# Pacing of the expert-weight prefetch ring: weight loads on the sync queue are released by a new count of issued result scatters

A Trainium2 kernel in raw Bass, reviewed for correctness before it was run.

## The reference

~~~python
import numpy as np
import jax
import jax.numpy as jnp
def _softmax(x, axis=-1):
    return jax.nn.softmax(x, axis=axis)
def _gelu(x):
    return jax.nn.gelu(x, approximate=True)
def _silu(x):
    return jax.nn.silu(x)
def _sigmoid(x):
    return jax.nn.sigmoid(x)
def _layernorm(x, axis=-1, eps=1e-05):
    m = jnp.mean(x, axis=axis, keepdims=True)
    v = jnp.var(x, axis=axis, keepdims=True)
    return (x - m) / jnp.sqrt(v + eps)
def _scatter_add(tgt, idx, src, axis=0):
    return tgt.at[idx].add(src)
def _segment_sum(src, seg, n):
    return jax.ops.segment_sum(src, seg, n)
kernel_name = 'mk_decoder_preln_d1_seqx_r4_af5c03'
def setup_inputs(seed: int=0):
    np.random.seed(seed)
    _w = jnp.asarray
    def _rec_inputs():
        import jax
        import jax.numpy as jnp
        _rk = jax.random.key(seed)
        x = 0.0003765 + 1 * jax.random.normal(jax.random.fold_in(_rk, 1), (8, 256, 512), jnp.float32)
        _lenS = 256 - jax.random.randint(jax.random.fold_in(_rk, 7), (8,), 0, max(1, 256 // 4) + 1, jnp.int32)
        _lenS2 = 256 - jax.random.randint(jax.random.fold_in(_rk, 8), (8,), 0, max(1, 256 // 4) + 1, jnp.int32)
        _ctx_2048P = jax.random.normal(jax.random.fold_in(_rk, 11), (8, 16, 512), jnp.float32)
        _ctx_2048c = jax.random.dirichlet(jax.random.fold_in(_rk, 511), 0.3 * jnp.ones((16,), jnp.float32), (8, 256))
        _ctx_2048t = jnp.einsum('bsk,bkd->bsd', _ctx_2048c, _ctx_2048P)
        _ctx_2048t = _ctx_2048t * jax.lax.rsqrt(jnp.mean(jnp.square(_ctx_2048t)) + 1e-12) * 0.953939
        ctx_2048 = -0.000292821 + 1.00034 * (_ctx_2048t + 0.3 * jax.random.normal(jax.random.fold_in(_rk, 611), (8, 256, 512), jnp.float32))
        return (x, ctx_2048)
    x, ctx_2048 = _rec_inputs()
    def _L0_attn_setup():
        import jax, jax.numpy as jnp
        import numpy as np
        B, S, DIM = (2, 512, 512)
        H, KVH = (16, 8)
        HD = DIM // H
        WIN = 128
        GLOB = 64
        NEG = -1000000000.0
        def _alibi_slopes(n):
            cp2 = 2.0 ** jnp.floor(jnp.log2(jnp.float32(n)))
            base = 2.0 ** (-2.0 ** (-(jnp.log2(cp2) - 3.0)))
            powers = jnp.arange(1, 1 + n, dtype=jnp.float32)
            return jnp.power(base, powers)
        def _rope_tables(head_dim, seq_len, dtype=jnp.float32, base=10000.0):
            half = head_dim // 2
            freqs = 1.0 / base ** (jnp.arange(0, half, dtype=dtype) / half)
            t = jnp.arange(seq_len, dtype=dtype)
            f = jnp.outer(t, freqs)
            return (jnp.sin(f)[None, None], jnp.cos(f)[None, None])
        def _rotary(x, sin, cos):
            x1, x2 = jnp.split(x, 2, axis=-1)
            return jnp.concatenate([x1 * cos - x2 * sin, x1 * sin + x2 * cos], axis=-1)
        def _window_mask(seq_len):
            i = jnp.arange(seq_len)[:, None]
            j = jnp.arange(seq_len)[None, :]
            m = jnp.where(jnp.abs(i - j) <= WIN // 2, 0.0, NEG)
            m = jnp.where((i < GLOB) | (j < GLOB), 0.0, m)
            return m
        key = jax.random.key(seed)
        k1, k2, k3, k4 = jax.random.split(key, 4)
        x = jax.random.normal(k1, (B, S, DIM), dtype=jnp.float32)
        Wq = jax.random.normal(k2, (DIM, DIM), dtype=jnp.float32) * 0.02
        Wkv = jax.random.normal(k3, (DIM, 2 * KVH * HD), dtype=jnp.float32) * 0.02
        Wo = jax.random.normal(k4, (DIM, DIM), dtype=jnp.float32) * 0.02
        bo = jnp.zeros((DIM,), dtype=jnp.float32)
        return {'x': x, 'Wq': Wq, 'Wkv': Wkv, 'Wo': Wo, 'bo': bo}
    _L0_attn_all = _L0_attn_setup()
    _L0_attn_in = {k: v for k, v in _L0_attn_all.items() if k in ('Wq', 'Wkv', 'Wo', 'bo')}
    del _L0_attn_all
    def _L0_xattn_setup():
        import jax, jax.numpy as jnp
        import numpy as np
        key = jax.random.key(seed)
        k1, k2, k3, k4, k5 = jax.random.split(key, 5)
        B, D_MODEL, L = (2, 256, 512)
        HEAD_DIM = 8
        H = D_MODEL // HEAD_DIM
        return {'k': jax.random.normal(k1, (B, D_MODEL, L), dtype=jnp.float32), 'v': jax.random.normal(k2, (B, D_MODEL, L), dtype=jnp.float32), 'q': jax.random.normal(k3, (B, D_MODEL, L), dtype=jnp.float32), 'ssm_kernel': jax.random.normal(k4, (H, L), dtype=jnp.float32), 'D': jax.random.normal(k5, (H,), dtype=jnp.float32), 'head_dim': HEAD_DIM}
    _L0_xattn_all = _L0_xattn_setup()
    _L0_xattn_in = {k: v for k, v in _L0_xattn_all.items() if k in ('ssm_kernel', 'D')}
    del _L0_xattn_all
    def _L0_ffn_setup():
        import jax, jax.numpy as jnp
        import numpy as np
        E = 64
        K = 6
        NG = 8
        TKG = 4
        SCALE = 2.5
        CAP = 128
        def _router(x, gate_w, e_bias):
            logits = x.astype(jnp.float32) @ gate_w.T
            scores = jax.nn.sigmoid(logits)
            sc = scores + e_bias[None, :]
            T = x.shape[0]
            gs = sc.reshape(T, NG, E // NG)
            grp_score = jax.lax.top_k(gs, 2)[0].sum(-1)
            _, gidx = jax.lax.top_k(grp_score, TKG)
            gmask = jax.nn.one_hot(gidx, NG, dtype=sc.dtype).sum(1)
            emask = jnp.repeat(gmask, E // NG, axis=1)
            masked = jnp.where(emask > 0, sc, -jnp.inf)
            _, idx = jax.lax.top_k(masked, K)
            w = jnp.take_along_axis(scores, idx, axis=1)
            w = w / (w.sum(-1, keepdims=True) + 1e-20) * SCALE
            return (idx, w)
        def _relu2(h):
            return jnp.square(jax.nn.relu(h))
        def _moe(x, idx, w, w1, w2):
            T, D = x.shape
            e_flat = idx.reshape(-1)
            tok = jnp.repeat(jnp.arange(T), K)
            oh = jax.nn.one_hot(e_flat, E, dtype=jnp.float32)
            pos = jnp.cumsum(oh, axis=0) - oh
            pos = (pos * oh).sum(-1).astype(jnp.int32)
            keep = pos < CAP
            slot = jnp.where(keep, pos, CAP)
            xd = jnp.zeros((E, CAP + 1, D), x.dtype).at[e_flat, slot].set(x[tok])
            h = _relu2(jnp.einsum('ecd,eid->eci', xd, w1))
            yd = jnp.einsum('eci,edi->ecd', h, w2)
            gate = w.reshape(-1)[:, None] * keep[:, None].astype(x.dtype)
            y_assign = yd[e_flat, slot] * gate
            return jnp.zeros((T, D), x.dtype).at[tok].add(y_assign)
        key = jax.random.key(seed)
        ks = jax.random.split(key, 6)
        D, I, SH, T = (512, 256, 1024, 512)
        x = jax.random.normal(ks[0], (1, T, D), jnp.float32)
        gate_w = jax.random.normal(ks[1], (E, D), jnp.float32) * D ** (-0.5)
        e_bias = jnp.zeros((E,), jnp.float32)
        w1 = jax.random.normal(ks[2], (E, I, D), jnp.float32) * D ** (-0.5)
        w2 = jax.random.normal(ks[3], (E, D, I), jnp.float32) * I ** (-0.5)
        su = jax.random.normal(ks[4], (SH, D), jnp.float32) * D ** (-0.5)
        sd = jax.random.normal(ks[5], (D, SH), jnp.float32) * SH ** (-0.5)
        return {'hidden_states': x, 'gate_w': gate_w, 'e_bias': e_bias, 'w1': w1, 'w2': w2, 'shared_up_w': su, 'shared_down_w': sd}
    _L0_ffn_all = _L0_ffn_setup()
    _L0_ffn_in = {k: v for k, v in _L0_ffn_all.items() if k in ('gate_w', 'e_bias', 'w1', 'w2', 'shared_up_w', 'shared_down_w')}
    del _L0_ffn_all
    return {'x': x, 'ctx_2048': ctx_2048, 'L0_attn_Wq': _L0_attn_in['Wq'], 'L0_attn_Wkv': _L0_attn_in['Wkv'], 'L0_attn_Wo': _L0_attn_in['Wo'], 'L0_attn_bo': _L0_attn_in['bo'], 'L0_xattn_ssm_kernel': _L0_xattn_in['ssm_kernel'], 'L0_xattn_D': _L0_xattn_in['D'], 'L0_ffn_gate_w': _L0_ffn_in['gate_w'], 'L0_ffn_e_bias': _L0_ffn_in['e_bias'], 'L0_ffn_w1': _L0_ffn_in['w1'], 'L0_ffn_w2': _L0_ffn_in['w2'], 'L0_ffn_shared_up_w': _L0_ffn_in['shared_up_w'], 'L0_ffn_shared_down_w': _L0_ffn_in['shared_down_w']}
def reference(x, ctx_2048, L0_attn_Wq, L0_attn_Wkv, L0_attn_Wo, L0_attn_bo, L0_xattn_ssm_kernel, L0_xattn_D, L0_ffn_gate_w, L0_ffn_e_bias, L0_ffn_w1, L0_ffn_w2, L0_ffn_shared_up_w, L0_ffn_shared_down_w):
    import jax
    import jax.numpy as jnp
    def _L0_attn_ref(x, Wq, Wkv, Wo, bo):
        import jax, jax.numpy as jnp
        import numpy as np
        B, S, DIM = (2, 512, 512)
        H, KVH = (16, 8)
        HD = DIM // H
        WIN = 128
        GLOB = 64
        NEG = -1000000000.0
        def _alibi_slopes(n):
            cp2 = 2.0 ** jnp.floor(jnp.log2(jnp.float32(n)))
            base = 2.0 ** (-2.0 ** (-(jnp.log2(cp2) - 3.0)))
            powers = jnp.arange(1, 1 + n, dtype=jnp.float32)
            return jnp.power(base, powers)
        def _rope_tables(head_dim, seq_len, dtype=jnp.float32, base=10000.0):
            half = head_dim // 2
            freqs = 1.0 / base ** (jnp.arange(0, half, dtype=dtype) / half)
            t = jnp.arange(seq_len, dtype=dtype)
            f = jnp.outer(t, freqs)
            return (jnp.sin(f)[None, None], jnp.cos(f)[None, None])
        def _rotary(x, sin, cos):
            x1, x2 = jnp.split(x, 2, axis=-1)
            return jnp.concatenate([x1 * cos - x2 * sin, x1 * sin + x2 * cos], axis=-1)
        def _window_mask(seq_len):
            i = jnp.arange(seq_len)[:, None]
            j = jnp.arange(seq_len)[None, :]
            m = jnp.where(jnp.abs(i - j) <= WIN // 2, 0.0, NEG)
            m = jnp.where((i < GLOB) | (j < GLOB), 0.0, m)
            return m
        b, s, dim = x.shape
        complexity = jax.nn.sigmoid(jnp.sum(jnp.abs(x), axis=-1, keepdims=True))
        q = jnp.dot(x * complexity, Wq)
        kv = jnp.dot(x, Wkv)
        k, v = jnp.split(kv, 2, axis=-1)
        q = q.reshape(b, s, H, HD).transpose(0, 2, 1, 3)
        k = k.reshape(b, s, KVH, HD).transpose(0, 2, 1, 3)
        v = v.reshape(b, s, KVH, HD).transpose(0, 2, 1, 3)
        sin, cos = _rope_tables(HD, s, dtype=x.dtype)
        q = _rotary(q, sin, cos)
        k = _rotary(k, sin, cos)
        r = H // KVH
        k = jnp.repeat(k, r, axis=1)
        v = jnp.repeat(v, r, axis=1)
        scale = 1.0 / jnp.sqrt(jnp.float32(HD)).astype(x.dtype)
        qk = jnp.einsum('bhid,bhjd->bhij', q, k) * scale
        slopes = _alibi_slopes(H)
        pos = jnp.arange(s)
        dist = -jnp.abs(pos[:, None] - pos[None, :]).astype(jnp.float32)
        qk = qk + slopes[:, None, None] * dist
        m = _window_mask(s)
        qk = jnp.where(m != 0.0, qk, NEG)
        attn = jax.nn.softmax(qk, axis=-1)
        out = jnp.einsum('bhij,bhjd->bhid', attn, v)
        out = out.transpose(0, 2, 1, 3).reshape(b, s, dim)
        out = jnp.dot(out, Wo) + bo
        return out
    def _L0_xattn_ref(k, v, q, ssm_kernel, D, head_dim):
        import jax, jax.numpy as jnp
        import numpy as np
        B, HD, L = k.shape
        H = HD // head_dim
        fft_size = 2 * L
        k_ = k.reshape(B, H, head_dim, L)
        v_ = v.reshape(B, H, head_dim, L)
        q_ = q.reshape(B, H, head_dim, L)
        kv = jnp.einsum('bhil,bhjl->bijhl', k_, v_)
        kv_f = jnp.fft.rfft(kv, n=fft_size)
        kernel_f = jnp.fft.rfft(ssm_kernel, n=fft_size)
        y = jnp.fft.irfft(kv_f * kernel_f, n=fft_size)[..., :L]
        out = y + kv * D[None, None, None, :, None]
        out = jnp.einsum('bijhl,bhil->bjhl', out, q_)
        out = jnp.transpose(out, (0, 2, 1, 3)).reshape(B, H * head_dim, L)
        return out.astype(k.dtype)
    def _L0_ffn_ref(hidden_states, gate_w, e_bias, w1, w2, shared_up_w, shared_down_w):
        import jax, jax.numpy as jnp
        import numpy as np
        E = 64
        K = 6
        NG = 8
        TKG = 4
        SCALE = 2.5
        CAP = 128
        def _router(x, gate_w, e_bias):
            logits = x.astype(jnp.float32) @ gate_w.T
            scores = jax.nn.sigmoid(logits)
            sc = scores + e_bias[None, :]
            T = x.shape[0]
            gs = sc.reshape(T, NG, E // NG)
            grp_score = jax.lax.top_k(gs, 2)[0].sum(-1)
            _, gidx = jax.lax.top_k(grp_score, TKG)
            gmask = jax.nn.one_hot(gidx, NG, dtype=sc.dtype).sum(1)
            emask = jnp.repeat(gmask, E // NG, axis=1)
            masked = jnp.where(emask > 0, sc, -jnp.inf)
            _, idx = jax.lax.top_k(masked, K)
            w = jnp.take_along_axis(scores, idx, axis=1)
            w = w / (w.sum(-1, keepdims=True) + 1e-20) * SCALE
            return (idx, w)
        def _relu2(h):
            return jnp.square(jax.nn.relu(h))
        def _moe(x, idx, w, w1, w2):
            T, D = x.shape
            e_flat = idx.reshape(-1)
            tok = jnp.repeat(jnp.arange(T), K)
            oh = jax.nn.one_hot(e_flat, E, dtype=jnp.float32)
            pos = jnp.cumsum(oh, axis=0) - oh
            pos = (pos * oh).sum(-1).astype(jnp.int32)
            keep = pos < CAP
            slot = jnp.where(keep, pos, CAP)
            xd = jnp.zeros((E, CAP + 1, D), x.dtype).at[e_flat, slot].set(x[tok])
            h = _relu2(jnp.einsum('ecd,eid->eci', xd, w1))
            yd = jnp.einsum('eci,edi->ecd', h, w2)
            gate = w.reshape(-1)[:, None] * keep[:, None].astype(x.dtype)
            y_assign = yd[e_flat, slot] * gate
            return jnp.zeros((T, D), x.dtype).at[tok].add(y_assign)
        orig = hidden_states.shape
        x = hidden_states.reshape(-1, orig[-1])
        idx, wts = _router(x, gate_w, e_bias)
        shared = _relu2(x @ shared_up_w.T) @ shared_down_w.T
        routed = _moe(x, idx, wts.astype(x.dtype), w1, w2)
        return (shared + routed).reshape(orig)
    x = x + _L0_attn_ref(_layernorm(x, axis=-1), L0_attn_Wq, L0_attn_Wkv, L0_attn_Wo, L0_attn_bo)
    x = x + _L0_xattn_ref(ctx_2048, ctx_2048, _layernorm(x, axis=-1), L0_xattn_ssm_kernel, L0_xattn_D, 8)
    x = x + _L0_ffn_ref(_layernorm(x, axis=-1), L0_ffn_gate_w, L0_ffn_e_bias, L0_ffn_w1, L0_ffn_w2, L0_ffn_shared_up_w, L0_ffn_shared_down_w)
    return x
_drawn_inputs = setup_inputs
def setup_inputs(seed=0):
    import zlib
    import numpy as np
    out = dict(_drawn_inputs(seed))
    spreads = {'L0_attn_bo': (0.0, 0.1), 'L0_ffn_e_bias': (0.0, 0.495)}
    factors = {'L0_attn_Wq': 7.068,
     'L0_ffn_gate_w': 3.627,
     'L0_ffn_w1': 3.752,
     'L0_ffn_w2': 3.428,
     'L0_ffn_shared_up_w': 2.808}
    for name, (base, spread) in spreads.items():
        noise = np.random.default_rng([zlib.crc32(name.encode()), seed]).standard_normal(out[name].shape)
        drawn = base * np.exp(spread * noise) if base else spread * noise
        out[name] = jnp.asarray(drawn.astype(out[name].dtype))
    for name, factor in factors.items():
        out[name] = (out[name] * factor).astype(out[name].dtype)
    return out
~~~

## The kernel before

This version passed the check below.

Parts that the change does not touch are left out, as marked.

~~~python
import numpy as np
from contextlib import ExitStack
import concourse.bass as bass
from concourse import mybir
P = 128
B, S, D = 8, 256, 512
T = B * S
NT = T // P
DC = D // P
H, KVH, HD = 16, 8, 32
NEG = -1e9
WIN, GLOB = 128, 64
PAIRS = B // 2
QK = D + D // 2
QB = 3
SH, SD = 32, 8
NPAIR = 36
E, K, NG, TKG, CAP, I = 64, 6, 8, 4, 128, 256
SHD = 1024
ROWS = T + P
XW = D + E
EPS = 1e-5
TILES3 = list(range(1, NT, 2)) + list(range(0, NT, 2))
NBANK = 8
class Fills:
    def __init__(self, before, names, times=1):
        self.before, self.at, per = list(before), {}, [0] * NBANK
        for name, bank in names:
            assert name not in self.at, name
            self.at[name] = (bank, per[bank])
            per[bank] += 1
        self.per = per
        self.after = [a + times * b for a, b in zip(before, per)]
    def bank(self, name):
        return self.at[name][0]
    def free(self, name, i=0):
        bank, n = self.at[name]
        return (self.before[bank] + n + 1) + i * self.per[bank]
    def drained(self, name, i=0):
        return self.free(name, i) + 1
    def all_drained(self, bank):
        return self.after[bank] + 1
    def filled(self, name, i=0):
        bank, n = self.at[name]
        return (self.before[bank] + n + 1) + i * self.per[bank]
def program(nc, a, out):
    f32, u32 = mybir.dt.float32, mybir.dt.uint32
    ALU, ACT, AX = mybir.AluOpType, mybir.ActivationFunctionType, mybir.AxisListType
    V, G, A, TE = nc.vector, nc.gpsimd, nc.scalar, nc.tensor
    ds = bass.ds
    toep = nc.dram_tensor("toeplitz_rows", (SH, P + D), f32, kind="Internal").ap()
    xrows = nc.dram_tensor("token_rows", (ROWS, XW), f32, kind="Internal").ap()
    ctx = ExitStack()
    with ctx:
        def sb(name, shape, dt=f32):
            return ctx.enter_context(nc.sbuf_tensor(name, shape, dt))
        def sem(name):
            return ctx.enter_context(nc.semaphore(name))
        X = sb("residual", [P, NT, D])
        QT2 = sb("features_T", [P, DC, T])
        x3T = QT2
        ident = sb("ident", [P, P])
        stats1 = sb("stats1", [P, 4, 6])
        meanvar1 = sb("meanvar1", [P, 4, 2])
        rstd1 = sb("rstd1", [P, 4])
        stats = sb("stats", [P, NT, 6])
        meanvar = sb("meanvar", [P, NT, 2])
        rstd = sb("rstd", [P, NT])
        minus_half = sb("minus_half", [P, NT])
        zeros = sb("zeros", [P, D])
        kpad = sb("padded_kernels", [SH, P + D])
        dcol = sb("skip_gain", [SH, 1])
        idxU = sb("slot_rows_u32", [P, E + 8], u32)
        idxg = sb("gather_rows", [P, 8], u32)
        idxs = sb("scatter_rows", [P, 2], u32)
        idxt = sb("tile_scatter_rows", [P, 1], u32)
        tile_rows = sb("tile_rows", [P, NT // 2])
        AREA = 34400
        arena = sb("arena", [P, AREA])
        place = [0]
        def carve(shape, at=None, rows=P):
            n = int(np.prod(shape))
            if at is not None:
                place[0] = at
            v = arena[0:rows, place[0]:place[0] + n]
            place[0] += n
            assert place[0] <= AREA, place[0]
            if len(shape) > 1:
                names = "abcde"[:len(shape)]
                v = v.rearrange(f"p ({' '.join(names)}) -> p {' '.join(names)}",
                                **{c: s for c, s in zip(names, shape)})
            return v
        wq = carve([DC, D], at=0)
        wkv = carve([DC, D])
        wo = carve([DC, D])
        bo = carve([D])
        rope = carve([2, 2, HD])
        bias = carve([KVH, QB, P])
        xln = carve([4, D])
        xl2 = xln
        xlnT = carve([DC, 4, P])
        by_cos = carve([3, QK])
        roped = carve([3, QK])
        qT = carve([3, 2, 4, 64])
        vlo = carve([2, D // 2])
        vkey = carve([2, QB, D // 2])
        prob = carve([2, KVH, QB, P])
        pT = carve([KVH, QB, P])
        negmax = carve([2, KVH, QB])
        rowsum = carve([2, KVH, QB])
        rinv = carve([2, KVH, QB])
        inv_s = carve([64])
        asum = carve([4])
        edec = carve([4])
        cgate = carve([3])
        spare = QT2[:].rearrange("p c t -> p (c t)")
        kT = spare[:, 0:4 * 192].rearrange("p (b c t) -> p b c t", b=2, c=2)
        by_sin = spare[:, 3072:3072 + 3 * QK].rearrange("p (m d) -> p m d", m=3)
        oT = carve([2, 4, S])
        NTR = 4
        tring = carve([NTR, D], at=0)
        cring = carve([NTR, DC * B, 12])
        O2 = carve([DC, B, S])
        kvb = carve([NTR, DC * B, NPAIR], at=11904)
        qx = carve([NTR, DC * B, 12])
        prodb = carve([2, DC * B, 8, 8])
        halfsum = carve([2, 2 * B, 8, 4])
        assert place[0] <= 25088
        oeven = carve([NT // 2, D], at=11904)
        NW = 4
        wring = carve([NW, 2048], at=16896)
        suT = carve([DC, SHD])
        sdT = carve([SHD // P, D])
        gwT = carve([DC, E])
        ebias = carve([E])
        tri = carve([64])
        NX = 4
        x3 = carve([NX, D], at=0)
        W = carve([NT, E], at=9216)
        t1 = carve([NT, E])
        t2 = carve([NT, E])
        t3 = carve([NT, E])
        t4 = carve([NT, E])
        t5 = carve([NT, E])
        g1 = carve([NT, 8])
        g2 = carve([NT, 8])
        m8 = carve([NT, 8])
        cnt = carve([NT])
        assert place[0] <= 16896, place[0]
        sel = carve([NT // 2, 2, E], at=8192)
        rev = carve([T // 2], at=12288)
        key = carve([T // 2])
        best = carve([2 * CAP])
        kvals = carve([P], rows=E)
        empty = carve([P], rows=E)
        idxf = carve([P], rows=E)
        slotno = carve([P], rows=E)
        hid = carve([2, SHD // P, D], at=0)
        UE = 8
        xg = carve([UE, XW], at=8192)
        xgT = carve([2, DC, P])
        hrel = carve([2, 2, P])
        hsq = carve([2, 2, P])
        ysb = carve([2, D])
        ytile = carve([D], at=0)
        htile = carve([SHD // P, P])
        ps = ctx.enter_context(nc.psum_tensor("ps", [P, NBANK, 512], f32))
        full = [sem(f"bank{k}_filled") for k in range(NBANK)]
        empt = [sem(f"bank{k}_drained") for k in range(NBANK)]
        w_loaded = sem("attention_weights_loaded")
        tables_loaded = sem("rope_bias_wo_loaded")
        x_loaded = sem("x_loaded")
        consts_ready = sem("consts_ready")
        small_loaded = sem("small_loaded")
        pad_ready = sem("padded_kernels_ready")
        toep_written = sem("toeplitz_written")
        zero_written = sem("zero_rows_written")
        stats_ready = sem("ln1_stats_ready")
        rstd_ready = sem("ln1_rstd_ready")
        xln_ready = sem("xln_ready")
        bo_added = sem("bo_added")
        asum_ready = sem("asum_ready")
        edec_ready = sem("edec_ready")
        rope_ready = sem("rope_ready")
        max_ready = sem("row_max_ready")
        inverse_ready = sem("inverse_row_sums_ready")
        exp_ready = sem("exponentials_ready")
        prob_ready = sem("prob_ready")
        stats2_ready = sem("ln2_stats_ready")
        rstd2_ready = sem("ln2_rstd_ready")
        xl2_ready = sem("xl2_ready")
        head_loaded = [sem(f"head_slot{k}_loaded") for k in range(NTR)]
        kv_ready = sem("kv_products_ready")
        qx_ready = sem("q_cyclic_ready")
        ffnw_loaded = sem("ffn_weights_loaded")
        conv_filled = [sem(f"head_slot{k}_multiplied") for k in range(NTR)]
        conv_used = [sem(f"head_slot{k}_products_taken") for k in range(NTR)]
        half_ready = sem("head_half_sums_ready")
        conv_done = sem("heads_convolved")
        even_added = sem("even_tiles_added")
        stats3_ready = sem("ln3_stats_ready")
        rstd3_ready = sem("ln3_rstd_ready")
        x3_ready = [sem(f"x3_slot{k}_ready") for k in range(NX)]
        x3_written = [sem(f"x3_slot{k}_written") for k in range(NX)]
        score_ready = sem("exp_logits_ready")
        sel_ready = sem("selection_ready")
        rev_ready = sem("token_keys_ready")
        gates_ready = sem("gates_ready")
        gates_written = sem("gates_written")
        idxf_ready = sem("slot_tokens_ready")
        idx_ready = sem("slot_rows_ready")
        hid_ready = sem("shared_hidden_ready")
        wexp_loaded = [sem(f"expert_weights_slot{k}_loaded") for k in range(NW)]
        xg_loaded = [sem(f"gathered_slot{k}_loaded") for k in range(UE)]
        y_filled = [sem(f"expert_out_slot{k}_filled") for k in range(UE)]
        y_ready = [sem(f"expert_rows{k}_ready") for k in range(2)]
        hsq_ready = sem("expert_hidden_ready")
        htile_ready = sem("shared_tile_hidden_ready")
        tile_ready = sem("shared_tile_ready")
        added = sem("rows_added_to_the_result")
        scatter_landed = sem("scatter_landed")
        out_written = sem("result_rows_begun")
        names = []
        turn = [0]
        def rot(*fills):
            for f in fills:
                names.append((f, turn[0] % NBANK))
                turn[0] += 1
        def scores(b, c):
            rot(*[("s", b, c, g) for g in range(4)])
        def prepared_fills(part):
            rot(*{"xT": [("xT", u) for u in range(4)],
                  "qk": [(f, m) for m in range(3) for f in "qk"],
                  "kqT": [(f, m) for m in range(3) for f in ("kT", "qT")]}[part])
        def pair_fills(more):
            scores(0, 0)
            scores(0, 1)
            rot(("vhi",), ("vlo",))
            rot(*[("pT", 0, 0, q) for q in range(QB)])
            scores(1, 0)
            if more:
                prepared_fills("xT")
            rot(*[("pT", 0, 1, q) for q in range(QB)])
            scores(1, 1)
            if more:
                prepared_fills("qk")
            rot(*[("pv", 0, c) for c in range(2)])
            rot(*[("pT", 1, 0, q) for q in range(QB)])
            rot(*[("pT", 1, 1, q) for q in range(QB)])
            rot(("mean", 0))
            if more:
                prepared_fills("kqT")
            rot(*[("pv", 1, c) for c in range(2)])
            rot(("mean", 1), *[("wo", b, h) for b in range(2) for h in range(2)])
        for part in ("xT", "qk", "kqT"):
            prepared_fills(part)
        FA0 = Fills([0] * NBANK, names)
        names = []
        pair_fills(True)
        FA = Fills(FA0.after, names, PAIRS - 1)
        names = []
        pair_fills(False)
        FA1 = Fills(FA.after, names)
        FQ = Fills(FA1.after, [(("x2T", t), 4 + t % 4) for t in range(NT)])
        names = [(("o", t), 4 * (t % 2) + t // 2 % 4) for t in sorted(range(NT), key=lambda t: t % 2)]
        names += [(("x3T", t), 4 + k % 4) for k, t in enumerate(TILES3)]
        names += [(("logit", 0), 2), (("logit", 1), 3)]
        names += [(("selT", q), 4 + q) for q in range(2)] + [(("idxT",), 7)]
        FC = Fills(FQ.after, names)
        names = []
        for c in range(2):
            names += [(("up", c, j), j % 4) for j in range(SHD // P)]
            names += [(("dn", c, j), 4 + (4 * c + j) % 3) for j in range(4)]
        FS = Fills(FC.after, names)
        FE = Fills(FS.after, [(("xgT", s), s % 2) for s in range(UE)] + [(("h", s), 2 + s % 2) for s in range(UE)]
                   + [(("tile_up", k), 6) for k in range(2)] + [(("tile_dn",), 7)],
                   E // UE)
        block = ctx.enter_context(nc.Block())
        @block.sync
        def _(sp):
            sp.dma_start(X[:, 0:4, :], a["x"][0:4 * P, :].rearrange("(t p) d -> p t d", p=P)).then_inc(x_loaded, 16)
            for s in (*empt, *conv_used, *conv_filled, *y_filled, *y_ready, hsq_ready, tile_ready):
                sp.sem_inc(s, 1)
            sp.sem_inc(scatter_landed, 3)
            sp.sem_inc(conv_done, 2)
            sp.sem_inc(x_loaded, 16)
            sp.wait_ge(tables_loaded, 16 * 4)
            with sp.Fori(1, PAIRS) as i:
                sp.wait_ge(x_loaded, i * 16 + 16)
                sp.dma_start(X[:, ds(i * 4, 4), :],
                             a["x"][ds(i * (4 * P), 4 * P), :].rearrange("(t p) d -> p t d", p=P)).then_inc(x_loaded, 16)
            sp.wait_ge(consts_ready, 1)
            sp.dma_start(out[T:ROWS, :], zeros[:]).then_inc(zero_written, 16)
            sp.dma_start(xrows[T:ROWS, 0:D], zeros[:]).then_inc(zero_written, 16)
            sp.dma_start(xrows[T:ROWS, D:XW], zeros[:, 0:E]).then_inc(zero_written, 16)
            sp.wait_ge(pad_ready, 1)
            sp.dma_start(toep[:], kpad[:]).then_inc(toep_written, 16)
            sp.wait_ge(full[FA1.bank(("vlo",))], FA1.filled(("vlo",)))
            sp.wait_ge(toep_written, 16)
            toep_v = bass.AP(toep.tensor, 1, [[P + D, SH], [1, P], [1, D]])
            with sp.Fori(0, SH // NTR) as i:
                for s in range(NTR):
                    sp.wait_ge(conv_filled[s], i + 1)
                    sp.wait_ge(toep_written, 16)
                    sp.dma_start(tring[:, s:s + 1, :], toep_v[ds(i * NTR + s, 1), :, :].rearrange("h p d -> p h d"))\
                      .then_inc(head_loaded[s], 16)
                    sp.dma_start(cring[:, s, :, :].rearrange("p m i -> p (m i)"),
                                 a["ctxE"][ds((i * NTR + s) * P, P), :]).then_inc(head_loaded[s], 16)
            for k, t in enumerate(TILES3):
                sp.wait_ge(x3_ready[k % NX], k // NX + 1)
                sp.dma_start(xrows[t * P:(t + 1) * P, 0:D], x3[:, k % NX, :]).then_inc(x3_written[k % NX], 16)
            sp.wait_ge(gates_ready, 1)
            sp.dma_start(xrows[0:T, D:XW].rearrange("(t p) c -> p t c", p=P), W).then_inc(gates_written, 16)
            with sp.Fori(0, E // UE) as i:
                for s in range(UE):
                    sp.wait_ge(y_filled[(s - NW) % UE], i + (s // NW + 1))
                    sp.wait_ge(gates_ready, 1)
                    sp.dma_start(wring[:, s % NW, :], a["wexp"][ds((i * UE + s) * P, P), :])\
                      .then_inc(wexp_loaded[s % NW], 16)
            sp.wait_ge(added, 16 * (E + NT // 2))
        @block.gpsimd
        def _(pool):
            G.memset(ident[:], 0.0)
            G.memset(minus_half[:], -0.5)
            G.memset(zeros[:], 0.0)
            G.memset(kpad[:, 0:P], 0.0)
            G.memset(inv_s, 1.0 / S)
            G.iota(tile_rows[:], [[P, NT // 2]], base=T // 2, channel_multiplier=1, allow_small_or_imprecise_dtypes=True)
            G.drain()
            G.affine_select(out=ident[:], in_=ident[:], compare_op=ALU.not_equal, fill=1.0, base=0,
                            pattern=[[-1, P]], channel_multiplier=1).then_inc(consts_ready, 1)
            def ln1_rstd(i):
                pool.wait_ge(stats_ready, i + 1)
                G.tensor_tensor(rstd1[:], rstd1[:], minus_half[:, 0:4], ALU.pow).then_inc(rstd_ready, 1)
            def add_bias(i):
                pool.wait_ge(xln_ready, i * 4 + 4)
                G.tensor_tensor(X[:, ds(i * 4, 4), :], X[:, ds(i * 4, 4), :],
                                bo.unsqueeze(1).broadcast_to((P, 4, D)), ALU.add).then_inc(bo_added, 1)
            def rotate(F, n):
                for m in range(3):
                    for f in "kq":
                        pool.wait_ge(empt[F.bank((f, m))], F.drained((f, m), n))
                    G.tensor_tensor(roped[:, m, :], by_cos[:, m, :], by_sin[:, m, :], ALU.add).then_inc(rope_ready, 1)
            def softmax(b, c, i):
                pool.wait_ge(inverse_ready, i * 4 + (2 * b + c + 1))
                for q in range(QB):
                    e = prob[:, b, 4 * c:4 * c + 4, q, :]
                    G.tensor_tensor(e, e, rinv[:, b, 4 * c:4 * c + 4, q:q + 1].broadcast_to((P, 4, P)), ALU.mult)\
                     .then_inc(prob_ready, 1)
            def attention(F, n, i, more):
                softmax(0, 0, i)
                if more:
                    ln1_rstd(i + 1)
                softmax(0, 1, i)
                softmax(1, 0, i)
                softmax(1, 1, i)
                if more:
                    rotate(F, n)
                    add_bias(i + 1)
            ln1_rstd(0)
            rotate(FA0, 0)
            pool.wait_ge(tables_loaded, 16 * 4)
            add_bias(0)
            pool.wait_ge(small_loaded, 32)
            G.tensor_tensor(kpad[:, P:P + 1], kpad[:, P:P + 1], dcol[:], ALU.add).then_inc(pad_ready, 1)
            with pool.Fori(0, PAIRS - 1) as i:
                attention(FA, i, i, True)
            attention(FA1, 0, PAIRS - 1, False)
            def pair_products(s, i):
                pool.wait_ge(head_loaded[s], i * 32 + 32)
                pool.wait_ge(conv_filled[s], i + 1)
                c = cring[:, s, :, :]
                G.tensor_tensor(kvb[:, s, :, 0:32].rearrange("p m (d i) -> p m d i", d=4),
                                c[:, :, 0:SD].unsqueeze(2).broadcast_to((P, DC * B, 4, SD)),
                                bass.AP(c.tensor, c.offset, [list(c.ap[0]), [12, DC * B], [1, 4], [1, SD]]),
                                ALU.mult)
                G.tensor_tensor(kvb[:, s, :, 32:36], c[:, :, 0:4], c[:, :, 4:8], ALU.mult).then_inc(kv_ready, 1)
            def half_sums(s, i):
                pool.wait_ge(conv_used[s], i + 2)
                pv = prodb[:, s % 2, 2 * B:, :, :].rearrange("p m j k -> p (m j) k")
                G.tensor_tensor(halfsum[:, s % 2].rearrange("p m j k -> p (m j) k"), pv[:, :, 0:4], pv[:, :, 4:8],
                                ALU.add).then_inc(half_ready, 1)
            pair_products(0, 0)
            pair_products(1, 0)
            pool.wait_ge(stats2_ready, 1)
            G.tensor_tensor(rstd[:], rstd[:], minus_half[:], ALU.pow).then_inc(rstd2_ready, 1)
            last = SH // NTR - 1
            with pool.Fori(0, last) as i:
                for s in range(NTR):
                    pair_products((s + 2) % NTR, i + (s + 2) // NTR)
                    half_sums(s, i)
            for s in range(NTR):
                if s < NTR - 2:
                    pair_products(s + 2, last)
                half_sums(s, last)
            for t in range(0, NT, 2):
                pool.wait_ge(empt[FC.bank(("o", t))], FC.drained(("o", t)))
                G.tensor_tensor(X[:, t, :], X[:, t, :], oeven[:, t // 2, :], ALU.add).then_inc(even_added, 1)
            for half in range(2):
                pool.wait_ge(stats3_ready, half + 1)
                r = rstd[:].rearrange("p (k g) -> p g k", g=2)[:, 1 - half, :]
                G.tensor_tensor(r, r, minus_half[:, 0:NT // 2], ALU.pow).then_inc(rstd3_ready, 1)
            pool.wait_ge(sel_ready, 1)
            G.iota(rev, [[-1, T // 2]], base=T // 2, channel_multiplier=0, allow_small_or_imprecise_dtypes=True)
            G.iota(slotno, [[1, P]], base=0, channel_multiplier=0, allow_small_or_imprecise_dtypes=True)\
             .then_inc(rev_ready, 1)
            for c in range(2):
                for j in range(SHD // P):
                    pool.wait_ge(empt[FS.bank(("up", c, j))], FS.drained(("up", c, j)))
                    G.tensor_tensor(hid[:, c % 2, j, :], hid[:, c % 2, j, :], hid[:, c % 2, j, :], ALU.mult)\
                     .then_inc(hid_ready, 1)
            for k in range(NX):
                pool.wait_ge(x3_written[k], 16 * (NT // NX))
            pool.wait_ge(gates_written, 16)
            pool.wait_ge(zero_written, 16 * 3)
            pool.wait_ge(idx_ready, 1)
            def gather(s):
                pool.indirect_dma_start(xg[:, s, :], None, xrows, bass.IndirectOffsetOnAxis(ap=idxg[:, s:s + 1], axis=0))\
                    .then_inc(xg_loaded[s], 16)
            def scatter(s, i, before):
                pool.wait_ge(y_ready[s % 2], i * (UE // 2) + (s // 2 + 2))
                if before is not None:
                    pool.wait_ge(added, before)
                    pool.sem_inc(scatter_landed, 1)
                pool.indirect_dma_start(out, bass.IndirectOffsetOnAxis(ap=idxs[:, s % 2:s % 2 + 1], axis=0),
                                        ysb[:, s % 2, :], None, compute_op=ALU.add).then_inc(added, 16)
            def scatter_tile(i):
                pool.wait_ge(tile_ready, i + 2)
                pool.wait_ge(added, i * (16 * (UE + 1)) + 16 * UE)
                pool.sem_inc(scatter_landed, 1)
                pool.indirect_dma_start(out, bass.IndirectOffsetOnAxis(ap=idxt[:, 0:1], axis=0),
                                        ytile, None, compute_op=ALU.add).then_inc(added, 16)
            last = E // UE - 1
            for s in range(UE):
                gather(s)
            pool.wait_ge(out_written, 16 * 3)
            scatter(0, 0, None)
            with pool.Fori(0, last) as i:
                for s in range(UE):
                    if s == UE - 1:
                        scatter_tile(i)
                    scatter((s + 1) % UE, i + (s + 1) // UE, i * (16 * (UE + 1)) + 16 * (s + 1 + (s + 1) // UE))
                    gather(s)
            for s in range(UE - 1):
                scatter(s + 1, last, last * (16 * (UE + 1)) + 16 * (s + 1))
            scatter_tile(last)
        @block.scalar
        def _(act):
            def load(dst, name, s):
                act.dma_start(dst, a[name]).then_inc(s, 16)
            load(wq, "wq", w_loaded)
            load(wkv, "wkv", w_loaded)
            load(rope, "rope", tables_loaded)
            load(bo, "bo", tables_loaded)
            load(bias, "bias", tables_loaded)
            load(wo, "wo", tables_loaded)
            load(kpad[:, P:], "kern", small_loaded)
            load(dcol[:], "skip", small_loaded)
            def evacuate(fills, name, i, dst, src, scale=None):
                bank = fills.bank(name)
                act.wait_ge(full[bank], fills.filled(name, i))
                kw = {} if scale is None else {"scale": scale}
                A.activation(dst, src, ACT.Copy, **kw).then_inc(empt[bank], 1)
            def quad(bank, rows=P):
                return ps[0:rows, bank, :].rearrange("p (c t) -> p c t", c=4)
            def exps(b, c, i):
                for k in range(4 * c, 4 * c + 4):
                    act.wait_ge(max_ready, i * 16 + (8 * b + k + 1))
                    for q in range(QB):
                        ins = A.activation(prob[:, b, k, q, :], prob[:, b, k, q, :], ACT.Exp,
                                           bias=negmax[:, b, k, q:q + 1], scale=1.0,
                                           accum_out=rowsum[:, b, k, q:q + 1])
                    ins.then_inc(exp_ready, 1)
            def probs_T(F, n, b, c):
                for q in (0, 2):
                    name = ("pT", b, c, q)
                    evacuate(F, name, n, pT[:, 4 * c:4 * c + 4, q, :], quad(F.bank(name)))
            def by_token(o):
                return o.rearrange("p r (q t) -> p r q t", t=64)
            def by_block(bank):
                return ps[:, bank, 0:QB * P].rearrange("p (q r t) -> p r q t", q=QB, r=2)
            def attended(F, n, b):
                name = ("pv", b, 0)
                evacuate(F, name, n, by_token(oT[:, b, 0:2, 64:S]), by_block(F.bank(name)))
            def gate_exps(i):
                act.wait_ge(asum_ready, i + 1)
                A.activation(edec, asum, ACT.Exp, scale=-1.0).then_inc(edec_ready, 1)
            def tokens_T(F, n):
                for u in range(4):
                    name = ("xT", u)
                    src = quad(F.bank(name))
                    if u == 2:
                        act.wait_ge(full[F.bank(name)], F.filled(name, n))
                        A.activation(xlnT[:, :, 1, 64:P], src[:, :, 0:64], ACT.Copy)
                        A.activation(xlnT[:, :, 1, 0:64], src[:, :, 64:P], ACT.Copy).then_inc(empt[F.bank(name)], 1)
                    else:
                        evacuate(F, name, n, xlnT[:, :, {0: 0, 1: 2, 3: 3}[u], :], src)
            def lower_v(F, n):
                bank = F.bank(("vlo",))
                act.wait_ge(full[bank], F.filled(("vlo",), n))
                A.activation(vlo, ps[:, bank, :].rearrange("p (b d) -> p b d", b=2), ACT.Copy)
                for b in range(2):
                    rows = slice(64, P) if b == 0 else slice(0, 64)
                    for q in (1, 2):
                        ins = A.activation(vkey[0:64, b, q, :], ps[rows, bank, b * 256:(b + 1) * 256], ACT.Copy)
                ins.then_inc(empt[bank], 1)
            def qk_T(F, n):
                bank = F.bank(("kT", 0))
                act.wait_ge(full[bank], F.filled(("kT", 0), n))
                A.activation(kT[:, :, :, 0:64], ps[:, bank, 0:2 * P].rearrange("p (c b t) -> p b c t", c=2, b=2),
                             ACT.Copy).then_inc(empt[bank], 1)
                for m in range(3):
                    evacuate(F, ("qT", m), n, qT[:, m, :, :, :].rearrange("p n k t -> p k n t"),
                             quad(F.bank(("qT", m))).rearrange("p k (n t) -> p k n t", n=2))
            def attention(F, n, i, more):
                exps(0, 0, i)
                exps(0, 1, i)
                lower_v(F, n)
                probs_T(F, n, 0, 0)
                if more:
                    tokens_T(F, n)
                probs_T(F, n, 0, 1)
                exps(1, 0, i)
                if more:
                    gate_exps(i + 1)
                exps(1, 1, i)
                attended(F, n, 0)
                probs_T(F, n, 1, 0)
                probs_T(F, n, 1, 1)
                if more:
                    qk_T(F, n)
                attended(F, n, 1)
            tokens_T(FA0, 0)
            gate_exps(0)
            qk_T(FA0, 0)
            with act.Fori(0, PAIRS - 1) as i:
                attention(FA, i, i, True)
            attention(FA1, 0, PAIRS - 1, False)
            for t in range(NT):
                name = ("x2T", t)
                evacuate(FQ, name, 0, QT2[:, :, t * P:(t + 1) * P], quad(FQ.bank(name)))
            load(suT, "suT", ffnw_loaded)
            load(sdT, "sdT", ffnw_loaded)
            load(gwT, "gwT", ffnw_loaded)
            load(ebias, "ebias", ffnw_loaded)
            load(tri, "tri", ffnw_loaded)
            A.drain()
            qv = QT2[:].rearrange("p l (b s) -> p (l b) s", b=B)
            with act.Fori(0, SH // NTR) as i:
                for s in range(NTR):
                    h = i * NTR + s
                    act.wait_ge(conv_used[s], i + 1)
                    A.activation(qx[:, s, :, 0:SD], qv[:, :, ds(h * SD, SD)], ACT.Copy)
                    A.activation(qx[:, s, :, SD:12], qv[:, :, ds(h * SD, 4)], ACT.Copy).then_inc(qx_ready, 1)
            for t in range(0, NT, 2):
                evacuate(FC, ("o", t), 0, oeven[:, t // 2, :], ps[:, FC.bank(("o", t)), :])
            for t in TILES3:
                name = ("x3T", t)
                evacuate(FC, name, 0, x3T[:, :, t * P:(t + 1) * P], quad(FC.bank(name)))
            for k in range(2):
                act.wait_ge(full[2 + k], FC.filled(("logit", k)))
                A.activation(t1[:, 8 * k:8 * k + 8, :], ps[:, 2 + k, :].rearrange("p (t e) -> p t e", e=E),
                             ACT.Exp, scale=-1.0).then_inc(empt[2 + k], 1)
            out_v = out[0:T, :].rearrange("(t p) d -> p t d", p=P)
            act.dma_start(out_v[:, NT // 2:, :], X[:, NT // 2:, :]).then_inc(out_written, 16)
            for k in range(NX):
                act.wait_ge(x3_written[k], 16 * (NT // NX))
            for c in range(2):
                for j in range(SHD // P):
                    bank = FS.bank(("up", c, j))
                    act.wait_ge(full[bank], FS.filled(("up", c, j)))
                    A.activation(hid[:, c % 2, j, :], ps[:, bank, :], ACT.Relu).then_inc(empt[bank], 1)
            for c in range(2):
                act.wait_ge(empt[FS.bank(("dn", c, 3))], FS.drained(("dn", c, 3)))
                act.dma_start(out_v[:, 4 * c:4 * c + 4, :], X[:, 4 * c:4 * c + 4, :]).then_inc(out_written, 16)
            with act.Fori(0, E // UE) as i:
                for s in range(UE):
                    evacuate(FE, ("xgT", s), i, xgT[:, s % 2, :, :], quad(FE.bank(("xgT", s))))
# ... lines 579 to 590 left out
        def _(dve):
# ... lines 592 to 981 left out
            def experts(i, more):
                for s in range(UE):
                    if s < UE - 1:
                        hidden_squared(s + 1, i)
                    elif more:
                        hidden_squared(0, i + 1)
                    dve.wait_ge(y_filled[s], i + 2)
                    dve.wait_ge(scatter_landed, i * (UE + 1) + (s + 2 if s >= 2 else s + 1))
                    dve.wait_ge(xg_loaded[s], i * 16 + 16)
# ... lines 991 to 1009 left out
        def _(pe):
# ... lines 1011 to 1232 left out
            def hidden(s, i):
                pe.wait_ge(empt[FE.bank(("xgT", s))], FE.drained(("xgT", s), i))
                pe.wait_ge(wexp_loaded[s % NW], i * (16 * UE // NW) + (16 * (s // NW) + 16))
                bank = fill(FE, ("h", s), i)
                for j in range(2):
                    ins = product(ps[:, bank, j * P:(j + 1) * P],
                                  [(wring[:, s % NW, c * I + j * P:c * I + (j + 1) * P], xgT[:, s % 2, c, :])
                                   for c in range(DC)])
                ins.then_inc(full[bank], 1)
            def outputs(s, i):
                pe.wait_ge(hsq_ready, i * UE + (s + 2))
                pe.wait_ge(y_ready[s % 2], i * (UE // 2) + (s // 2 + 1))
                product(ps[:, 4 + s % 2, :], [(hsq[:, s % 2, j, :], wring[:, s % NW, DC * I + j * D:DC * I + (j + 1) * D])
                                              for j in range(2)]).then_inc(y_filled[s], 1)
            def tile_part(s, i):
                if s in (0, 2):
# ... lines 1249 to 1282 left out
def constants():
# ... lines 1284 to 1301 left out
    tri = np.tile((np.arange(8)[None, :] < np.arange(8)[:, None]).astype(f).reshape(1, 64), (P, 1))
    return rope, bias, tri
def kernel(x, ctx_2048, L0_attn_Wq, L0_attn_Wkv, L0_attn_Wo, L0_attn_bo, L0_xattn_ssm_kernel, L0_xattn_D,
# ... lines 1305 to 1307 left out
    C = np.ascontiguousarray
# ... lines 1309 to 1329 left out
    aps = {n: nc.dram_tensor(n, v.shape, mybir.dt.from_np(v.dtype), kind="ExternalInput").ap()
           for n, v in arrays.items()}
    out = nc.dram_tensor("out", (ROWS, D), mybir.dt.float32, kind="ExternalOutput").ap()
# ... lines 1333 to 1336 left out
~~~

## The change

The four-slot ring of expert weights used to be refilled as soon as the tensor engine had finished an expert's output product. This version makes each weight load wait until GpSimd has issued the scatter of the expert that last used the slot, so that the large load queues behind the small scatter on the shared DMA engines. A tiny memset placed after each expert scatter in the GpSimd stream increments the new semaphore `scatter_begun`. The semaphore starts with `NW` credits so that the first four loads go out at once.

~~~diff
--- before.py
+++ after.py
@@ -74,8 +74,9 @@
         idxg = sb("gather_rows", [P, 8], u32)
         idxs = sb("scatter_rows", [P, 2], u32)
         idxt = sb("tile_scatter_rows", [P, 1], u32)
         tile_rows = sb("tile_rows", [P, NT // 2])
+        begun_mark = sb("begun_mark", [P, 1])
         AREA = 34400
         arena = sb("arena", [P, AREA])
         place = [0]
         def carve(shape, at=None, rows=P):
@@ -218,8 +219,9 @@
         htile_ready = sem("shared_tile_hidden_ready")
         tile_ready = sem("shared_tile_ready")
         added = sem("rows_added_to_the_result")
         scatter_landed = sem("scatter_landed")
+        scatter_begun = sem("scatter_descriptors_written")
         out_written = sem("result_rows_begun")
         names = []
         turn = [0]
         def rot(*fills):
@@ -281,8 +283,9 @@
             sp.dma_start(X[:, 0:4, :], a["x"][0:4 * P, :].rearrange("(t p) d -> p t d", p=P)).then_inc(x_loaded, 16)
             for s in (*empt, *conv_used, *conv_filled, *y_filled, *y_ready, hsq_ready, tile_ready):
                 sp.sem_inc(s, 1)
             sp.sem_inc(scatter_landed, 3)
+            sp.sem_inc(scatter_begun, NW)
             sp.sem_inc(conv_done, 2)
             sp.sem_inc(x_loaded, 16)
             sp.wait_ge(tables_loaded, 16 * 4)
             with sp.Fori(1, PAIRS) as i:
@@ -312,9 +315,9 @@
             sp.wait_ge(gates_ready, 1)
             sp.dma_start(xrows[0:T, D:XW].rearrange("(t p) c -> p t c", p=P), W).then_inc(gates_written, 16)
             with sp.Fori(0, E // UE) as i:
                 for s in range(UE):
-                    sp.wait_ge(y_filled[(s - NW) % UE], i + (s // NW + 1))
+                    sp.wait_ge(scatter_begun, i * UE + (s + 1))
                     sp.wait_ge(gates_ready, 1)
                     sp.dma_start(wring[:, s % NW, :], a["wexp"][ds((i * UE + s) * P, P), :])\
                       .then_inc(wexp_loaded[s % NW], 16)
             sp.wait_ge(added, 16 * (E + NT // 2))
@@ -423,8 +426,9 @@
                     pool.wait_ge(added, before)
                     pool.sem_inc(scatter_landed, 1)
                 pool.indirect_dma_start(out, bass.IndirectOffsetOnAxis(ap=idxs[:, s % 2:s % 2 + 1], axis=0),
                                         ysb[:, s % 2, :], None, compute_op=ALU.add).then_inc(added, 16)
+                G.memset(begun_mark[:], 0.0).then_inc(scatter_begun, 1)
             def scatter_tile(i):
                 pool.wait_ge(tile_ready, i + 2)
                 pool.wait_ge(added, i * (16 * (UE + 1)) + 16 * UE)
                 pool.sem_inc(scatter_landed, 1)
~~~

## The check

The check is the build for the chip, then a run in the instruction-level simulator with its race detector on. The run must end, and the outputs must be finite and agree with the reference within bounds. The ways it can end:

A. it passes
B. a data race: two accesses to the same memory (SBUF, PSUM or DRAM) that nothing orders, a PSUM bank conflict among them
C. a semaphore race: a wait that different increments can meet, or an increment or clear that is not ordered with a wait and can change what the wait sees
D. deadlock or hang: instructions wait on each other for ever, whether the build finds the cycle, the simulator stops, or the run times out
E. NaN or inf turns up in an output or on the way
F. wrong values: finite, but they differ from the reference by more than the check allows
G. a read of memory that was never written or still holds another tile's data, or an access out of bounds
H. the build refuses the kernel: no space, an operand or instruction that the hardware rules do not allow, or a check of the builder such as low-precision accumulation
I. the chip stops the program with an error

## The review, before the run

**Weight ring `wring`.** SP writes slot `e % 4` for expert `e = i*UE + s`. PE reads it in `hidden` and `outputs`.

The old guard was `y_filled[(s - NW) % UE]`. The new one is `sp.wait_ge(scatter_begun, i * UE + (s + 1))`, that is, a value of at least `e + 1`. With four credits from `sp.sem_inc(scatter_begun, NW)`, this asks for `e - 3` memsets, so scatters 0 to `e - 4` must have been issued.

Scatter `e - 4` sits behind `pool.wait_ge(y_ready[s % 2], ...)`. DVE raises `y_ready` after `dve.wait_ge(y_filled[s], i + 2)`, and PE raises `y_filled` on its output product. The chain PE, DVE, Pool, SP is therefore complete. It covers the earlier `hidden` reads through PE order, so the guard is stronger than the old one.

**Counts.** Pool issues one scatter before the loop, 7 × 8 = 56 inside it and 7 after it, which makes 64 memsets and a final value of 68. The largest wait is 7·8 + 8 = 64, which needs memsets for experts 0 to 59. For expert 4 the wait is 5, which is four credits plus the memset of expert 0. `scatter_tile` adds nothing to this semaphore, and the wait expects nothing from it.

**Semaphore order.** SP's credit precedes its own waits in program order. It also precedes Pool's first memset, because Pool waits for `zero_written` at 48, and those DMAs are issued by SP after the credit. All later increments come from one engine in order, so a given value always means the same scatters. `y_filled` loses its SP waiter but keeps DVE's. `outputs` waits on `y_ready`, so PE cannot run past DVE there.

**`wexp_loaded`.** Loads `e` and `e + 4` share a semaphore. Load `e + 4` needs scatter `e`, hence PE has already passed its wait for load `e`.

**Deadlock.** DVE takes `hidden_squared(s + 1)` before the output of `s`, so PE runs about one expert ahead. `hidden(e + 1)` then needs load `e + 1`, hence scatter `e - 3`, whose product is already past on PE. Scatter `e - 3` also waits for earlier scatters through `added`, and none of those depends on load `e + 1`.

The iteration boundary is the delicate case. Load 12 needs scatter 8, which follows `scatter_tile(0)` in the Pool stream. That needs `tile_ready` from iteration 0, whose tile fills belong to the same `FE` period. Loads 8 to 11 need only scatters 4 to 7, all issued before `scatter_tile(0)`, so PE can finish iteration 0 and enter the next. The tile code is partly left out, but DVE at expert 9 already waits for `scatter_landed` at 11, which is the increment made by `scatter_tile(0)`.

**First loads.** Experts 0 to 3 pass on credits and then on `gates_ready`, as before.

**`begun_mark`.** Nothing reads it and no other engine writes it, so there is no uninitialised read. Consecutive memsets do write the same 4 bytes per partition, and no semaphore orders memset `e` before memset `e + 1`. The wait on `added` covers the scatter, not the memset.

These are identical writes by one engine. The Trainium skill's GPSIMD page gives each core its own 16 partitions and describes the hazard as reading what a different core wrote, which does not happen here. The skill's PSUM page calls the GpSimd queue strict FIFO. The code also relies on ordered completion within Pool, since `rev_ready` hangs only on the second iota. A detector that objects even to same-engine rewrites would stop here, so this place deserves the least trust.

**Space and limits.** The arena takes 137,600 bytes per partition, `residual` and `features_T` 65,536, and the small tensors about 6.3 KB. That is near 209.4 KB against about 212,800 usable, so one more `[P, 1]` tensor fits. About 103 named semaphores are in use, under the 256 on the core, of which some are reserved. A memset with `then_inc` and a loop-register wait are forms that fit the existing code.

**Numerics.** No operand, no accumulation order and no scatter order changes.

Chances: A 76%, B 13%, C 4%, D 4%, E 0.5%, F 1%, G 0.5%, H 0.7%, I 0.3%.

Forecast: A

## The result

The version failed with a data race.

~~~text
RaceCondition: Single-core race (core 0)
WRITE(begun_mark) without proper synchronization with prior op WRITE(begun_mark) which is Pool instruction #216, but this WRITE is only synchronized with Pool instructions through #206.
Prior Instruction I-604 :  PL Memset out=[dt.float32@begun_mark_set:[[1, 128], [1, 1]]] mode=Const constant=0  update:S[scatter_descriptors_written]++1
Current Instruction I-624 :  PL Memset out=[dt.float32@begun_mark_set:[[1, 128], [1, 1]]] mode=Const constant=0  update:S[scatter_descriptors_written]++1
~~~

## The repair

A later version passed the same check. Against the failing version:

~~~diff
--- before.py
+++ after.py
@@ -421,18 +421,19 @@
                 pool.indirect_dma_start(xg[:, s, :], None, xrows, bass.IndirectOffsetOnAxis(ap=idxg[:, s:s + 1], axis=0))\
                     .then_inc(xg_loaded[s], 16)
             def scatter(s, i, before):
                 pool.wait_ge(y_ready[s % 2], i * (UE // 2) + (s // 2 + 2))
                 if before is not None:
                     pool.wait_ge(added, before)
                     pool.sem_inc(scatter_landed, 1)
                 pool.indirect_dma_start(out, bass.IndirectOffsetOnAxis(ap=idxs[:, s % 2:s % 2 + 1], axis=0),
                                         ysb[:, s % 2, :], None, compute_op=ALU.add).then_inc(added, 16)
+                pool.wait_ge(scatter_begun, i * UE + (s + NW))
                 G.memset(begun_mark[:], 0.0).then_inc(scatter_begun, 1)
             def scatter_tile(i):
                 pool.wait_ge(tile_ready, i + 2)
                 pool.wait_ge(added, i * (16 * (UE + 1)) + 16 * UE)
                 pool.sem_inc(scatter_landed, 1)
                 pool.indirect_dma_start(out, bass.IndirectOffsetOnAxis(ap=idxt[:, 0:1], axis=0),
                                         ytile, None, compute_op=ALU.add).then_inc(added, 16)
             last = E // UE - 1
             for s in range(UE):
~~~

## Why

The failing lines are the two added for the marker: the tile `begun_mark = sb("begun_mark", [P, 1])` and, at the end of every `scatter`, `G.memset(begun_mark[:], 0.0).then_inc(scatter_begun, 1)`. Each memset writes the same 4 bytes on all 128 partitions. Both instructions in the message are such memsets on Pool. Two neighbouring writes are ordered only by their place in Pool's stream, and the race detector does not count that as order.

What stands between the memset of expert `e - 1` and that of expert `e` does not help:

- `pool.wait_ge(added, before)` waits for scatter DMAs. Each scatter is issued before its own memset, so its landing says nothing about that memset.
- `pool.sem_inc(scatter_landed, 1)` is an increment, not a wait on a memset.
- `pool.wait_ge(y_ready[s % 2], ...)` brings back knowledge through DVE, PE and SP, but it is old. Load `e` waits for `scatter_begun` at `e + 1`. With four credits, that means the memsets up to `e - 4`.

So through load `e` memset `e` comes after memset `e - 4`. DVE takes `hidden_squared(s + 1)` before the output of `s`; if that waits for PE's `hidden(s + 1)`, load `e + 1` raises this to memset `e - 3`. No wait in `scatter` asks for memset `e - 1`. The first four loads pass on credits alone, so for experts 1 and 2 these loads bring back no memset at all.

The numbers in the message fit the first pair. In code order, going back from the memset of `scatter(0, 0, None)`, come one scatter, then eight gathers, then the last `hid` multiply. If each takes one Pool number and that memset is #216, the multiply is #206, the point through which the message says the write is synchronized. The multiply carries `hid_ready`, which could reach Pool again through `y_ready`. The numbering rule and the waits on `hid_ready` are not shown, so this is a fit and not a proof. The fault does not depend on which pair was caught first.

The repair is one line in front of the memset: `pool.wait_ge(scatter_begun, i * UE + (s + NW))`. Inside `scatter`, `i * UE + s` is the expert number `e`, so the wait is for `e + 4`. Four credits and the memsets 0 to `e - 1` make exactly `e + 4`.

The first call waits for 4 and is met by `sp.sem_inc(scatter_begun, NW)`. Every later call needs the previous memset to have completed. That memset precedes the wait in the same Pool stream, so the wait adds no cycle.

The line really orders the two writes; it does not hide them from the detector. Whether the unordered writes could change any value is a separate question, since all of them store zero and no printed code reads `begun_mark`.

The new SP guard, `sp.wait_ge(scatter_begun, i * UE + (s + 1))`, the credit line and the semaphore declaration are the same in the version that passed. They are not at fault. A `G.drain()` before the memset might also satisfy the check; not run.

The evidence does not settle whether a completed memset means that the preceding scatter's descriptors have been written, as the semaphore's name says. The safety of `wring` does not need it: each scatter already follows `y_ready`, which follows PE's last read of that slot. Neither run shows whether the new pacing gains speed.

## On a chip

Probably only the checker objects; no chip run is shown. Every write stores the same zero, and nothing printed reads `begun_mark`. The Trainium skill's GPSIMD Engine Reference has each core start the next instruction without waiting for the others, but always on its own 16 partitions, and the harm it reports is a read of what another core wrote, which does not occur here.

## The review in hindsight

The review found the right place and stated the mechanism: "no semaphore orders memset `e` before memset `e + 1`" and "The wait on `added` covers the scatter, not the memset." It named the cause and then forecast A, with B at 13%.

The step that went wrong is "These are identical writes by one engine." It answered whether the data could be harmed. The check asks whether two accesses to the same memory are ordered, and equal values do not order them.

Two supports were also weak. A strict FIFO queue fixes the order of starting, not that one Pool instruction has finished before the next writes. The pair of `iota` calls before `rev_ready` write two different tiles, `rev` and `slotno`, so they are no precedent for rewriting the same bytes.

The precedent in the kernel points the other way. `G.memset(ident[:], 0.0)` is separated from the `affine_select` that reads and rewrites `ident` by `G.drain()`, although both run on Pool. The marker has neither a drain nor a wait on its own semaphore. That contrast was visible before any run.

The counts of `scatter_begun`, the guard of `wring` and the absence of a deadlock were worked out correctly, and the passing repair keeps those lines.

## What to carry to other kernels

When a dummy instruction is added only to carry a semaphore increment, treat its output tile as a real buffer and ask what orders each write after the one before it. In this check, program order on one engine did not order two GpSimd writes to the same bytes, even with equal values and no reader. A wait by the same engine on the marker's own semaphore, at the credits plus the earlier marks, gave that order. A wait on a DMA issued before the marker does not cover the marker.
